# A change to a kernel

A Trainium2 kernel in Tile for eight cores. Each change is traced through the code before it is run; then its result is given, and at the end why.

## The inputs

From the reference program:

~~~python
kernel_name = 'mk_adaln_d1_jaxref_r4_3e44fa'
_drawn_inputs = setup_float32
def setup_float32(seed: int=0):
    np.random.seed(seed)
    _w = jnp.asarray
    def _L0_attn_setup():
        import jax, jax.numpy as jnp
        import numpy as np
        DIM = 256
        HEADS = 16
        HEAD_DIM = DIM // HEADS
        ROPE_BASE = 500000.0
        SCALE = HEAD_DIM ** (-0.5)
        def _rope_cos_sin(T, dtype=jnp.float32):
            inv_freq = 1.0 / ROPE_BASE ** (jnp.arange(0, HEAD_DIM, 2, dtype=jnp.float32) / HEAD_DIM)
            t = jnp.arange(T, dtype=jnp.float32)
            freqs = t[:, None] * inv_freq[None, :]
            emb = jnp.concatenate([freqs, freqs], axis=-1)
            return (jnp.cos(emb).astype(dtype), jnp.sin(emb).astype(dtype))
        def _rotate_half(x):
            x1, x2 = jnp.split(x, 2, axis=-1)
            return jnp.concatenate([-x2, x1], axis=-1)
        def _apply_rope(x, cos, sin):
            return x * cos + _rotate_half(x) * sin
        key = jax.random.key(0)
        k1, k2, k3 = jax.random.split(key, 3)
        B, T = (4, 1024)
        x = jax.random.normal(k1, (B, T, DIM), dtype=jnp.float32)
        W_qkv = jax.random.normal(k2, (DIM, 3 * DIM), dtype=jnp.float32) * DIM ** (-0.5)
        W_out = jax.random.normal(k3, (DIM, DIM), dtype=jnp.float32) * DIM ** (-0.5)
        return {'x': x, 'W_qkv': W_qkv, 'W_out': W_out}
    _L0_attn_in = _L0_attn_setup()
    def _L0_ffn_setup():
        import jax, jax.numpy as jnp
        import numpy as np
        E = 8
        K = 2
        CF = 1.25
        key = jax.random.key(0)
        kx, kr, kg, ku, kd = jax.random.split(key, 5)
        D, F = (256, 1024)
        x = jax.random.normal(kx, (4, 512, D), dtype=jnp.float32)
        router_w = 0.02 * jax.random.normal(kr, (E, D), dtype=jnp.float32)
        wg = jax.random.normal(kg, (E, D, F), dtype=jnp.float32) / np.sqrt(D)
        wu = jax.random.normal(ku, (E, D, F), dtype=jnp.float32) / np.sqrt(D)
        wd = jax.random.normal(kd, (E, F, D), dtype=jnp.float32) / np.sqrt(F)
        return {'x': x, 'router_w': router_w, 'wg': wg, 'wu': wu, 'wd': wd}
    _L0_ffn_in = _L0_ffn_setup()
    _L0_c = _w((lambda *s: np.random.randn(*s).astype(np.float32) * 0.05)(2, 256))
    _L0_wmod = _w((lambda *s: np.random.randn(*s).astype(np.float32) * 0.05)(256, 6 * 256) * 256 ** (-0.5))
    _d = {'L0_attn_x': _L0_attn_in['x'], 'L0_attn_W_qkv': _L0_attn_in['W_qkv'], 'L0_attn_W_out': _L0_attn_in['W_out'], 'L0_ffn_router_w': _L0_ffn_in['router_w'], 'L0_ffn_wg': _L0_ffn_in['wg'], 'L0_ffn_wu': _L0_ffn_in['wu'], 'L0_ffn_wd': _L0_ffn_in['wd'], 'L0_c': _L0_c, 'L0_wmod': _L0_wmod}
    _x0 = _d['L0_attn_x']
    _d['L0_attn_x'] = jax.random.normal(jax.random.fold_in(jax.random.key(0), 1), (2, 2048, 256), dtype=_x0.dtype)
    del _x0
    return _d
def setup_float32(seed=0):
    import zlib
    import numpy as np
    out = dict(_drawn_inputs(seed))
    spreads = {}
    factors = {'L0_attn_W_qkv': 7.195, 'L0_attn_W_out': 6.558}
    for name, (base, spread) in spreads.items():
        noise = np.random.default_rng([zlib.crc32(name.encode()), seed]).standard_normal(out[name].shape)
        drawn = base * np.exp(spread * noise) if base else spread * noise
        out[name] = jnp.asarray(drawn.astype(out[name].dtype))
    for name, factor in factors.items():
        out[name] = (out[name] * factor).astype(out[name].dtype)
    return out
def setup_inputs():
    return {k: jnp.asarray(v).astype(jnp.bfloat16) for k, v in setup_float32(0).items()}
~~~

## The kernel

This version passes the check below. Parts that the changes do not touch are left out, as marked.

~~~python
import numpy as np
import ml_dtypes
import concourse.bass as bass
from concourse import mybir
from concourse.libnrt import CoreAddress, get_dma_mask_from_physical, logical_to_physical_core_id
BF = mybir.dt.bfloat16
F32 = mybir.dt.float32
U32 = mybir.dt.uint32
I32 = mybir.dt.int32
I16 = mybir.dt.int16
AF = mybir.ActivationFunctionType
ALU = mybir.AluOpType
AX = mybir.AxisListType
G8 = [list(range(8))]
CORES = ("core_a", "core_b", "hbm")
CAP = 640
NTH = 16
NPASS = 5
BIG = 1024.0
MAGIC = 2.0 ** 23
INC0 = 3 * 16 + 4 * 8
def input_shard_spec():
    return {
        "L0_attn_x": ("core_a", ("core_b", "hbm"), None),
        "L0_c": ("core_a", None),
        "L0_ffn_wg": (CORES, None, None),
        "L0_ffn_wu": (CORES, None, None),
        "L0_ffn_wd": (CORES, None, None),
    }
def _const_bf():
    p = np.arange(128)
    ident = np.eye(128)
    upper = (p[:, None] < p[None, :]).astype(np.float64)
    ones = np.ones((128, 128))
    blk = (p[:, None] // 16 == p[None, :] // 16).astype(np.float64)
    iota = np.broadcast_to(p[None, :], (128, 128))
    tcol = np.broadcast_to(np.concatenate([np.repeat(np.arange(4), 8), np.full(32, 3)])[None, :], (128, 64))
    return np.concatenate([ident, upper, ones, blk, iota, tcol], 1).astype(ml_dtypes.bfloat16)
def _const_f32():
    p = np.arange(128)
    ident = np.eye(128)
    prow = p[:, None].astype(np.float64)
    thr = np.broadcast_to(np.arange(1, NTH + 1)[None, :], (128, NTH))
    i8 = np.broadcast_to(np.arange(8)[None, :], (128, 8))
    i5 = np.broadcast_to(np.arange(5)[None, :], (128, 5))
    c1 = np.broadcast_to((np.arange(8)[None, :] * 4 + np.arange(4)[:, None] + 1).reshape(1, 32), (128, 32))
    lo = np.broadcast_to(np.array([0, 0, 1, 2, 3])[None, :], (128, 5))
    hi = np.broadcast_to(np.array([2, 2, 2, 3, 3])[None, :], (128, 5))
    return np.concatenate([ident, prow, thr, i8, i5, c1, lo, hi], 1).astype(np.float32)
def _const_core():
# ... lines 51 to 57 left out
    for r in range(8):
# ... lines 59 to 62 left out
        cT = np.tile(c.T, (8, 1)) * 0.25
        sT = np.tile(s.T, (8, 1)) * 0.25
# ... lines 65 to 67 left out
def kernel(tc, ins, outs):
    nc = tc.nc
    V, S, P, T = nc.vector, nc.scalar, nc.gpsimd, nc.tensor
# ... lines 71 to 76 left out
    hall = nc.dram_tensor("hall", [4096, 256], BF)
    ag = nc.dram_tensor("ag", [5120, 256], BF)
    pool_cm = tc.sbuf_pool(name="sb", bufs=1)
    ps_cm = tc.psum_pool(name="ps", bufs=8)
    with pool_cm as sb, ps_cm as ps:
        def st(shape, dt, name, bufs=None):
            return sb.tile(shape, dt, name=name) if bufs is None else sb.tile(shape, dt, name=name, bufs=bufs)
        def bank(dt=F32, n=512):
            return ps.tile([128, n], dt, tag="bk", name="bk")
# ... lines 86 to 116 left out
        nc.sync.dma_start(out=wd[:], in_=ins["L0_ffn_wd"][0].rearrange("(k p) n -> p k n", p=128))
        ident, upper, ones, blk, iota = (cbf[:, i * 128:(i + 1) * 128] for i in range(5))
        identf = cf[:, 0:128]
        prow = cf[:, 128:129]
# ... lines 121 to 136 left out
        def warm(n, src=None):
            pw = bank()
            for _ in range(n):
                T.matmul(pw[:], wz[:, 0:128], wz[:] if src is None else src, start=True, stop=True)
        warm(10)
        epsb = st([128, 1], F32, "epsb")
# ... lines 143 to 150 left out
        def stats1(t):
            V.bn_stats(stt1[:, t, :], x[:, t, :])
            V.bn_aggr(mv1[:, t, :], stt1[:, t, :])
        def rstd1(h):
            hs = slice(2 * h, 2 * h + 2)
            S.activation(rs1[:, hs], mv1[:, hs, 1], AF.Ln, bias=epsb[:])
            S.activation(rs1[:, hs], rs1[:, hs], AF.Exp, scale=-0.5)
# ... lines 158 to 173 left out
        srep = st([128, 4, 128], BF, "srep")
        P.tensor_copy(srep[:], hl[:].rearrange("p k h -> p (k h)").unsqueeze(2).to_broadcast([128, 4, 128]))
        def mod_T(mT, cols):
            for i, c in enumerate(cols):
                for k in range(2):
                    for h in range(2):
                        T.matmul(mT[:, i:i + 1], wmod[:, k, c:c + 128], hl[:, k, h:h + 1], start=(k + h == 0), stop=(k + h == 2))
# ... lines 181 to 203 left out
        base = st([128, 4, 32], BF, "base")
        P.tensor_scalar(base[:, 0, :], prow.to_broadcast([128, 32]), -128.0, None, op0=ALU.add)
        P.tensor_copy(base[:, 1, :], c1)
        i5x = st([128, 5, 32], BF, "i5x")
        P.tensor_copy(i5x[:], i5.unsqueeze(2).to_broadcast([128, 5, 32]))
        jx = [st([128, NTH, 32], I16, f"jx{i}") for i in range(3)]
        thr_x = thr_m.unsqueeze(2).to_broadcast([128, NTH, 32])
        P.tensor_scalar(jx[0][:], thr_x, float(NTH ** 2), None, op0=ALU.mult)
        P.tensor_scalar(jx[1][:], thr_x, float(NTH), None, op0=ALU.mult)
# ... lines 213 to 255 left out
        def krope(u):
            us = slice(2 * u, 2 * u + 2)
            k4 = ksb[:, us, :].rearrange("p t (h d) -> p t h d", d=16)
            a4 = kt1[:, us, :].rearrange("p t (h d) -> p t h d", d=16)
            b4 = kt2[:, us, :].rearrange("p t (h d) -> p t h d", d=16)
            V.tensor_tensor(b4[:, :, :, 0:8], k4[:, :, :, 8:16], sink[:, us, 0:8].unsqueeze(2).to_broadcast([128, 2, 16, 8]), op=ALU.mult)
            V.tensor_tensor(b4[:, :, :, 8:16], k4[:, :, :, 0:8], sink[:, us, 8:16].unsqueeze(2).to_broadcast([128, 2, 16, 8]), op=ALU.mult)
            V.tensor_tensor(a4, k4, cosk[:, us, :].unsqueeze(2).to_broadcast([128, 2, 16, 16]), op=ALU.mult)
            V.tensor_tensor(kt1[:, us, :], kt1[:, us, :], kt2[:, us, :], op=ALU.add)
            V.tensor_scalar(kt2[:, us, :], kt1[:, us, :], 0.0, None, op0=ALU.min)
        def kexp(u):
            us = slice(2 * u, 2 * u + 2)
            S.activation(kt2[:, us, :], kt2[:, us, :], AF.Exp)
        def kmax(u):
            us = slice(2 * u, 2 * u + 2)
            V.tensor_scalar(kt1[:, us, :], kt1[:, us, :], 0.0, None, op0=ALU.max)
        def kfeat(u):
            us = slice(2 * u, 2 * u + 2)
            V.tensor_tensor(kft[:, us, :], kt1[:, us, :], kt2[:, us, :], op=ALU.add)
# ... lines 275 to 323 left out
        bds = st([128, 2, 8], BF, "bds")
        V.tensor_tensor(bds[:], kvs[:, :, 16:17].to_broadcast([128, 2, 8]), blk[:, 0:128:16].unsqueeze(1).to_broadcast([128, 2, 8]), op=ALU.mult)
        V.tensor_tensor(qf[:, 1, :], qa[:, 1, :], qt[:, 1, :], op=ALU.add)
        for g in range(2):
            V.tensor_tensor(bdk[:, g, :].rearrange("p (h v) -> p h v", v=16), kvs[:, g, 0:16].unsqueeze(1).to_broadcast([128, 8, 16]),
                            blk.rearrange("p (h v) -> p h v", v=16), op=ALU.mult)
        V.scalar_tensor_tensor(gab[:, 0:256], gab[:, 0:256], 0.25, pgs[:, 0:256], op0=ALU.max, op1=ALU.mult)
        wog = st([128, 2, 256], BF, "wog")
        P.tensor_tensor(wog[:], wo[:], gab[:, 0:256].unsqueeze(1).to_broadcast([128, 2, 256]), op=ALU.mult)
        S.copy(modc[:, 4:6], mT2[:, 0:2])
        S.activation(modc[:, 6:8], mT2[:, 2:4], AF.Identity, bias=1.0)
# ... lines 335 to 342 left out
        sbr = st([128, 2, 128], BF, "sbr")
        P.tensor_copy(sbr[:], modc[:, 4:6].unsqueeze(2).to_broadcast([128, 2, 128]))
        sbbc = st([128, 256], BF, "sbbc")
        cbbc = st([128, 256], BF, "cbbc")
# ... lines 347 to 361 left out
        def pa(t):
            return pas[t][:, 0:256]
        pd = bank()
        for t in range(4):
            for g in range(2):
                T.matmul(pd[:, t * 16 + g * 8:t * 16 + g * 8 + 8], qf[:, g, t * 128:(t + 1) * 128], bds[:, g, :], start=True, stop=True)
        pns = [bank(), bank()]
        def pn(t):
            return pns[t // 2][:, (t % 2) * 256:(t % 2) * 256 + 256]
        for t in range(4):
            for g in range(2):
                T.matmul(pn(t)[:, g * 128:(g + 1) * 128], qf[:, g, t * 128:(t + 1) * 128], bdk[:, g, :], start=True, stop=True)
        rden = st([128, 64], F32, "rden")
        V.tensor_scalar(rden[:], pd[:, 0:64], 1e-6, None, op0=ALU.max)
# ... lines 376 to 384 left out
        def rec(t):
            V.reciprocal(rden[:, t * 16:(t + 1) * 16], rden[:, t * 16:(t + 1) * 16])
        rec(0)
        for t in range(4):
            if t < 3:
                rec(t + 1)
            V.tensor_tensor(o_[:, t, :].rearrange("p (h v) -> p h v", v=16), pn(t).rearrange("p (h v) -> p h v", v=16),
                            rden[:, t * 16:(t + 1) * 16].unsqueeze(2).to_broadcast([128, 16, 16]), op=ALU.mult)
        def oTr(t):
            pt = bank(BF, 1024)
            for g in range(2):
                T.transpose(pt[:, g * 128:(g + 1) * 128], o_[:, t, g * 128:(g + 1) * 128], ident)
            S.copy(oT[:, t].rearrange("p g c -> p (g c)"), pt[:, 0:256])
        def wout(t):
            pas.append(bank())
            T.matmul(pa(t), ident, x[:, t, :], start=True, stop=False)
            for g in range(2):
                T.matmul(pa(t), oT[:, t, g, :], wog[:, g, :], start=False, stop=(g == 1))
        oTr(0)
        oTr(1)
# ... lines 405 to 416 left out
        def stats2(t):
            V.bn_stats(stt2[:, t, :], pa(t))
            V.bn_aggr(mv2[:, t, :], stt2[:, t, :])
        def rstd2(h):
            hs = slice(2 * h, 2 * h + 2)
            S.activation(rs2[:, hs], mv2[:, hs, 1], AF.Ln, bias=epsb[:])
            S.activation(rs2[:, hs], rs2[:, hs], AF.Exp, scale=-0.5)
        def norm2(t):
            V.tensor_scalar(h2n[:, t, :], x1[:, t, :], mv2[:, t, 0:1], rs2[:, t:t + 1], op0=ALU.subtract, op1=ALU.mult)
        pl = bank()
        def router(t):
            pt = bank(BF, 1024)
            for k in range(2):
                T.transpose(pt[:, k * 128:(k + 1) * 128], h2n[:, t, k * 128:(k + 1) * 128], ident)
            return pt
        def logits(t):
            for k in range(2):
                T.matmul(pl[:, t * 8:(t + 1) * 8], h2T[:, t, k, :], rTs[:, k, :], start=(k == 0), stop=(k == 1))
        def hcopy(t, pt):
            S.copy(h2T[:, t].rearrange("p k c -> p (k c)"), pt[:, 0:256])
# ... lines 437 to 459 left out
        pts.append(router(3))
        V.tensor_copy(h2T[:, 3].rearrange("p k c -> p (k c)"), pts[3][:, 0:256])
        logits(2)
        logits(3)
        S.activation(rabs[:], gabs[:], AF.Ln)
        S.activation(rabs[:], rabs[:], AF.Exp, scale=-1.0)
        lg = st([128, 4, 8], F32, "lg")
        V.tensor_tensor(lg[:], pl[:, 0:32].rearrange("p (t e) -> p t e", t=4), tie[:].unsqueeze(1).to_broadcast([128, 4, 8]), op=ALU.add)
        mx = st([128, 4, 8], F32, "mx")
        for t in range(4):
            V.max(mx[:, t, :], lg[:, t, :])
        ex = st([128, 4, 9], F32, "ex")
        V.tensor_tensor(ex[:, :, 0:8], lg[:], mx[:, :, 0:1].to_broadcast([128, 4, 8]), op=ALU.subtract)
        V.tensor_tensor(ex[:, :, 8], mx[:, :, 1], mx[:, :, 0], op=ALU.subtract)
        S.activation(ex[:], ex[:], AF.Exp)
        msk = st([128, 4, 8], F32, "msk")
        V.tensor_tensor(msk[:], lg[:], mx[:, :, 1:2].to_broadcast([128, 4, 8]), op=ALU.is_ge)
        den = st([128, 4], F32, "den")
        p12 = st([128, 4], F32, "p12")
        V.tensor_reduce(den[:], ex[:, :, 0:8], axis=AX.X, op=ALU.add)
        V.tensor_scalar(p12[:], ex[:, :, 8], 1.0, None, op0=ALU.add)
        V.scalar_tensor_tensor(den[:], den[:], 1e-6, p12[:], op0=ALU.mult, op1=ALU.add)
        V.tensor_tensor(msk[:], msk[:], ex[:, :, 0:8], op=ALU.mult)
        V.reciprocal(den[:], den[:])
        wsel = st([128, 8, 4], F32, "wsel")
        V.tensor_tensor(wsel[:].rearrange("p e t -> p t e"), msk[:], den[:].unsqueeze(2).to_broadcast([128, 4, 8]), op=ALU.mult)
        w_r = st([128, 8, 4], F32, "w_r")
        with tc.collective(replica_groups=G8, shared_outs=[w_r[:]], sems=1, stream="w") as cc:
            inc = cc.remote_dma_broadcast_einops(w_r[:], wsel[:], remote_sem=cc.sems[0], rearrange="R p S f -> S p R f")
            cc.wait_inc(cc.sems[0], inc, acquire=[w_r[:]])
        order.__exit__(None, None, None)
        iotax = st([128, 128, 32], BF, "iotax")
        z0 = st([128, 1], F32, "z0")
        P.tensor_scalar(z0[:], w_r[:, 0, 0:1], 0.0, None, op0=ALU.mult)
        for cq in range(4):
            S.activation(iotax[:, :, cq * 8:cq * 8 + 8], iota.unsqueeze(2).to_broadcast([128, 128, 8]), AF.Identity, bias=z0[:])
        ev = st([128, 4, 8, 256], BF, "ev")
        scn = st([128, 65], F32, "scn")
        zer = st([128, 64], F32, "zer")
        P.memset(zer[:], 0.0)
        P.memset(scn[:, 0:1], 0.0)
        P.tensor_tensor(h2b[:], h2n[:], cbbc[:].unsqueeze(1).to_broadcast([128, 4, 256]), op=ALU.mult)
        P.tensor_tensor(h2b[:, :, 1:256], h2b[:, :, 1:256], sbbc[:, 1:256].unsqueeze(1).to_broadcast([128, 4, 255]), op=ALU.add)
        sb0 = st([128, 1], F32, "sb0")
        P.tensor_scalar(sb0[:], w_r[:, 0, 0:1], 0.0, sbbc0[:], op0=ALU.mult, op1=ALU.add)
        P.tensor_scalar(h2b[:, :, 0], h2b[:, :, 0], sb0[:], None, op0=ALU.add)
        with tc.collective(replica_groups=G8, shared_outs=[hall[:, :]], sems=1, stream="h") as cc:
            inc = cc.remote_dma_broadcast_einops(hall[:, :], h2b[:], remote_sem=cc.sems[0], repeat="R p t d -> S (R t p) d")
            cc.wait_inc(cc.sems[0], inc, acquire=[hall[:, :]])
        rgate = st([128, 256], F32, "rgate")
        x1g = st([128, 4, 256], F32, "x1g")
        P.tensor_scalar(rabs[:], rabs[:], z0[:], None, op0=ALU.add)
        P.tensor_tensor(rgate[:], rabs[:], pgs[:, 256:512], op=ALU.mult)
        P.tensor_tensor(x1g[:], x1[:], rgate[:].unsqueeze(1).to_broadcast([128, 4, 256]), op=ALU.mult)
        order2 = tc.manual_schedule(engines={mybir.EngineType.PE, mybir.EngineType.DVE})
        order2.__enter__()
        wt = w_r[:].rearrange("p r t -> p t r")
        b4 = base[:].rearrange("p a (t r) -> p a t r", t=4)
        key = st([128, 32], I32, "key")
        dig = [st([128, 32], I16, f"dig{i}") for i in range(NPASS)]
        rem = [st([128, 32], F32, f"rem{i}") for i in range(3)]
        wpos = st([128, 32], BF, "wpos")
        tot = st([128, 1], F32, "tot")
        slk = st([128, 2], F32, "slk")
        sdiag = st([128, 128], BF, "sdiag")
        pw_ = bank()
        pp = bank()
        V.tensor_scalar(key[:].rearrange("p (t r) -> p t r", t=4), wt, float(NTH ** NPASS), None, op0=ALU.mult)
        V.tensor_scalar(dig[0][:], key[:], -127.5, 1.0 / 256, op0=ALU.add, op1=ALU.mult)
        gap = [[lambda: V.tensor_scalar(wpos[:].rearrange("p (t r) -> p t r", t=4), wt, 0.0, None, op0=ALU.is_gt),
                lambda: T.matmul(pw_[:, 0:32], ones, wpos[:], start=True, stop=True)],
               [lambda: V.tensor_reduce(tot[:], pw_[:, 0:32], axis=AX.X, op=ALU.add),
                lambda: V.tensor_scalar(slk[:, 0:1], tot[:], -0.25, MAGIC + CAP / 4, op0=ALU.mult, op1=ALU.add),
                lambda: V.tensor_scalar(slk[:, 1:2], slk[:, 0:1], -MAGIC, 0.0, op0=ALU.add, op1=ALU.max)],
               [lambda: V.tensor_copy(b4[:, 2], wt),
                lambda: V.tensor_scalar(sdiag[:], ident, slk[:, 1:2], None, op0=ALU.mult)],
               [lambda: V.tensor_tensor(b4[:, 3], wt, b4[:, 2], op=ALU.subtract)],
               []]
        for i in range(NPASS):
            cmp_ = st([128, NTH, 32], BF, "cmp", 2)
            pc = bank()
            jt = jx[(0, 1, 2, 1, 2)[i]]
            if i == 4:
                T.matmul(pp[:, 0:64], sdiag[:], tcol, start=True, stop=False)
            for c0, c1_ in ((0, 12), (12, 32)):
                V.tensor_tensor(cmp_[:, :, c0:c1_], dig[i][:, c0:c1_].unsqueeze(1).to_broadcast([128, NTH, c1_ - c0]), jt[:, :, c0:c1_], op=ALU.is_ge)
            for j in range(8):
                T.matmul(pc[:, 0:4 * NTH], ones, cmp_[:, :, 4 * j:4 * j + 4], start=(j == 0), stop=(j == 7))
            for g_ in gap[i]:
                g_()
            cnt = st([128, NTH], F32, "cnt", 2)
            V.tensor_reduce(cnt[:], pc[:, 0:4 * NTH].rearrange("p (b a) -> p b a", b=NTH), axis=AX.X, op=ALU.add)
            kj = st([128, NTH], F32, "kj", 2)
            kk = st([128, 1], F32, "kk", 2)
            V.tensor_scalar(kj[:], cnt[:], float(CAP) + 0.5, 0.0, op0=ALU.is_gt, op1=ALU.add, accum_out=kk[:])
            kx = kk[:].to_broadcast([128, 32])
            if i in (0, 1, 3):
                V.scalar_tensor_tensor(dig[i + 1][:], kx, -float(NTH ** (2 - i) if i < 2 else NTH), dig[i][:], op0=ALU.mult, op1=ALU.add)
            if i < 3:
                V.scalar_tensor_tensor(rem[i][:], kx, -float(NTH ** (4 - i)), (key if i == 0 else rem[i - 1])[:], op0=ALU.mult, op1=ALU.add)
            if i == 2:
                V.tensor_scalar(dig[3][:], rem[2][:], -1.0, 300.0, op0=ALU.max, op1=ALU.min)
        gb16 = st([128, 2, 32], BF, "gb16")
        V.tensor_scalar(gb16[:, 0, :], dig[4][:], kk[:], None, op0=ALU.is_gt)
        V.scalar_tensor_tensor(gb16[:, 1, :], dig[4][:], kk[:], wpos[:], op0=ALU.is_equal, op1=ALU.mult)
        gflat = gb16[:].rearrange("p a c -> p (a c)")
        pp2 = bank()
        T.matmul(pp2[:, 0:64], ones, gflat, start=True, stop=True)
        T.matmul(pp[:, 0:64], upper, gflat, start=False, stop=True)
        V.tensor_tensor_scan(scn[:, 1:65], pp2[:, 0:64], zer[:], 0.0, op0=ALU.add, op1=ALU.add)
        ab = st([128, 2, 32], F32, "ab")
        V.scalar_tensor_tensor(ab[:].rearrange("p a c -> p (a c)"), scn[:, 0:64], -BIG, pp[:, 0:64], op0=ALU.add, op1=ALU.add)
        V.tensor_tensor(ab[:], ab[:], gb16[:], op=ALU.mult)
        posi = st([128, 3, 32], I16, "posi")
        V.scalar_tensor_tensor(posi[:, 0, :], ab[:, 0, :], BIG, ab[:, 1, :], op0=ALU.add, op1=ALU.add)
        V.tensor_scalar(posi[:, 2, :], posi[:, 0, :], 7, None, op0=ALU.logical_shift_right)
        V.tensor_scalar(posi[:, 1, :], posi[:, 0, :], 127, None, op0=ALU.bitwise_and)
        pst = st([128, 8, 4], I32, "pst")
        S.copy(pst[:].rearrange("p r t -> p t r"), posi[:, 0, :].rearrange("p (t r) -> p t r", t=4))
        A = st([128, 128, 32], BF, "A")
        oh5 = st([128, 5, 32], BF, "oh5")
        pay = st([128, 4, 5, 32], BF, "pay")
        pi = bank()
        def build(eng, q):
            cs = slice(q * 8, min(q * 8 + 8, 32 - NP_))
            eng.tensor_tensor(A[:, :, cs], iotax[:, :, cs], posi[:, 1, cs].unsqueeze(1).to_broadcast([128, 128, cs.stop - cs.start]), op=ALU.is_equal)
        NP_ = 4
        posf = st([128, NP_], F32, "posf")
        V.tensor_copy(posf[:], posi[:, 1, 32 - NP_:32])
        Ap = st([128, NP_, 128], BF, "Ap")
        for c in range(NP_):
            P.tensor_scalar(Ap[:, c, :], iota, posf[:, c:c + 1], None, op0=ALU.is_equal)
        V.tensor_tensor(oh5[:], i5x[:], posi[:, 2, :].unsqueeze(1).to_broadcast([128, 5, 32]), op=ALU.is_equal)
        V.tensor_tensor(pay[:], oh5[:].unsqueeze(1).to_broadcast([128, 4, 5, 32]), base[:].unsqueeze(2).to_broadcast([128, 4, 5, 32]), op=ALU.mult)
        build(V, 0)
        build(V, 1)
        build(V, 2)
        build(V, 3)
        for c in range(32):
            T.matmul(pi[:, 0:20], A[:, :, c] if c < 32 - NP_ else Ap[:, c - 32 + NP_, :], pay[:, :, :, c].rearrange("p a b -> p (a b)"), start=(c == 0), stop=(c == 31))
        warm(6)
        inv = st([128, 4, 5], F32, "inv")
        V.tensor_copy(inv[:, 0, :], pi[:, 0:5])
        idg = st([128, 5], I32, "idg")
        V.scalar_tensor_tensor(idg[:], pi[:, 5:10], 128.0, inv[:, 0, :], op0=ALU.mult, op1=ALU.add)
        V.tensor_copy(inv[:, 1:4, :], pi[:, 5:20].rearrange("p (a b) -> p a b", b=5))
        gidx = idg[:].bitcast(U32)
        wsl = st([128, 5], F32, "wsl")
        V.tensor_tensor(wsl[:], inv[:, 2, :], inv[:, 3, :], op=ALU.add)
        emp = st([128, 5], F32, "emp")
        info = st([128, 6], F32, "info")
        info_r = st([128, 8, 6], F32, "info_r")
        tile_of = st([128, 5], I32, "tile_of")
        late = st([128, 5], F32, "late")
        late_h = st([128, 5], F32, "late_h")
        late_t = st([128, 1], F32, "late_t")
        late_s = st([128, 1], BF, "late_s")
        flag = st([128, 1], I32, "flag")
        V.tensor_scalar(emp[:], inv[:, 1, :], 0.5, 8192.0, op0=ALU.is_lt, op1=ALU.mult)
        V.tensor_scalar(tile_of[:], idg[:], 7, 3, op0=ALU.logical_shift_right, op1=ALU.bitwise_and)
        V.scalar_tensor_tensor(info[:, 0:5], inv[:, 1, :], 128.0, inv[:, 0, :], op0=ALU.mult, op1=ALU.add)
        V.tensor_tensor(late[:], tile_of[:], lo_t, op=ALU.is_lt)
        V.tensor_tensor(late_h[:], tile_of[:], hi_t, op=ALU.is_gt)
        V.tensor_tensor(info[:, 0:5], info[:, 0:5], emp[:], op=ALU.add)
        V.tensor_tensor(late[:], late[:], late_h[:], op=ALU.add)
        V.scalar_tensor_tensor(late[:], inv[:, 1, :], 0.5, late[:], op0=ALU.is_gt, op1=ALU.mult)
        V.tensor_reduce(info[:, 5:6], late[:], axis=AX.X, op=ALU.add)
        order2.__exit__(None, None, None)
        hg = [st([128, 256], BF, f"hg{c}") for c in range(5)]
        for c in range(5):
            P.indirect_dma_start(out=hg[c][:], out_offset=None, in_=hall[:, :],
                                 in_offset=bass.IndirectOffsetOnAxis(ap=gidx[:, c:c + 1], axis=0),
                                 bounds_check=4095, oob_is_err=False)
        hgT = st([128, 2, 640], BF, "hgT")
        act = st([128, 8, 640], BF, "act")
        yo = [st([128, 256], BF, f"yo{c}") for c in range(5)]
        acc = st([128, 2, 8, 256], BF, "acc")
        pos_r = st([128, 8, 4], I32, "pos_r")
        sg = [st([128, 256], F32, f"sg{i}") for i in range(4)]
        nsg = [0]
        def load_T(c):
            pt = bank(BF, 1024)
            for k in range(2):
                T.transpose(pt[:, k * 128:(k + 1) * 128], hg[c][:, k * 128:(k + 1) * 128], ident)
            (V.tensor_copy if c == 0 else S.copy)(hgT[:, :, c * 128:(c + 1) * 128], pt[:, 0:256].rearrange("p (k s) -> p k s", k=2))
        def gate_up(f, c0, c1_):
            a, b = c0 * 128, c1_ * 128
            p12_ = bank() if b - a <= 256 else None
            n = b - a
            for h, w in enumerate((wg, wu)):
                for k in range(2):
                    T.matmul(p12_[:, h * 256:h * 256 + n], w[:, k, f * 128:(f + 1) * 128], hgT[:, k, a:b], start=(k == 0), stop=(k == 1))
            s_ = sg[nsg[0] % 4]
            nsg[0] += 1
            S.activation(s_[:, 0:n], p12_[:, 0:n], AF.Silu)
            V.tensor_tensor(act[:, f, a:b], s_[:, 0:n], p12_[:, 256:256 + n], op=ALU.mult)
        def down(c):
            py = bank()
            for f in range(8):
                T.matmul(py[:, 0:256], act[:, f, c * 128:(c + 1) * 128], wd[:, f, :], start=(f == 0), stop=(f == 7))
            V.tensor_scalar(yo[c][:], py[:, 0:256], wsl[:, c:c + 1], None, op0=ALU.mult)
        pcq = st([128, 8, 4], I32, "pcq")
        row = st([128, 4, 8], F32, "row")
        rowx = st([128, 4, 8], F32, "rowx")
        rmin = st([128, 2, 4], F32, "rmin")
        tix = st([128, 2, 4], I32, "tix")
        tixu = tix[:].bitcast(U32)
        tkl = st([128, 3, 8], F32, "tkl")
        oh = st([128, 3, 8, 128], BF, "oh")
        ysum = st([128, 256], F32, "ysum")
        PAIRS = ((3, 0), (3, 1), (4, 1))
        def token_rows():
            V.tensor_scalar(pcq[:], pos_r[:], 7, None, op0=ALU.logical_shift_right)
            rv = row[:].rearrange("p t e -> p e t")
            V.scalar_tensor_tensor(rv, pcq[:], 896.0, pos_r[:], op0=ALU.mult, op1=ALU.add)
            V.scalar_tensor_tensor(row[:], i8.unsqueeze(1).to_broadcast([128, 4, 8]), 128.0, row[:], op0=ALU.mult, op1=ALU.add)
            V.tensor_reduce(rmin[:, 0, :], row[:], axis=AX.X, op=ALU.min)
            V.tensor_tensor(rowx[:], row[:], rmin[:, 0, :].unsqueeze(2).to_broadcast([128, 4, 8]), op=ALU.is_equal)
            V.scalar_tensor_tensor(rowx[:], rowx[:], 8192.0, row[:], op0=ALU.mult, op1=ALU.add)
            V.tensor_reduce(rmin[:, 1, :], rowx[:], axis=AX.X, op=ALU.min)
            V.tensor_copy(tix[:], rmin[:])
        def local_ids():
            for i, (c, b) in enumerate(PAIRS):
                V.tensor_scalar(tkl[:, i, :], info_r[:, :, c], ccf[:, b:b + 1], None, op0=ALU.subtract)
        def one_hot(i, e):
            V.tensor_scalar(oh[:, i, e, :], iota, tkl[:, i, e:e + 1], None, op0=ALU.is_equal)
        def token_gather(t, j, n):
            P.indirect_dma_start(out=gg[:, t, j, :], out_offset=None, in_=ag[0:n * 1024, :],
                                 in_offset=bass.IndirectOffsetOnAxis(ap=tixu[:, j, t:t + 1], axis=0),
                                 bounds_check=n * 1024 - 1, oob_is_err=False)
        out_v = out.rearrange("b s d -> (b s) d").rearrange("(r t p) d -> t p r d", t=4, p=128)
        y = st([128, 4, 256], BF, "y")
        with tc.collective(replica_groups=G8, shared_outs=[acc[:], ev[:], ag[:, :], info_r[:], pos_r[:]], sems=13, stream="c") as cc:
            def exchange(c):
                if c < 3:
                    dst, pat = ag[c * 1024:(c + 1) * 1024, :], "R p d -> S (R p) d"
                else:
                    dst, pat = acc[:, c - 3], "R p d -> S p R d"
                inc = cc.remote_dma_broadcast_einops(dst, yo[c][:], remote_sem=cc.sems[c if c < 4 else 12], repeat=pat, local_sem=cc.sems[9])
                cc.wait_inc(cc.sems[c if c < 4 else 12], inc, acquire=[dst])
            pcs = {}
            def residual(t):
                pcs[t] = bank()
                T.matmul(pcs[t][:, 0:256], identf, x1g[:, t, :], start=True, stop=False)
            def experts(t, i, stop):
                for e in range(8):
                    T.matmul(pcs[t][:, 0:256], oh[:, i, e, :], acc[:, PAIRS[i][0] - 3, e, :], start=False, stop=(stop and e == 7))
            def gathered(t):
                for j in range(2):
                    T.matmul(pcs[t][:, 0:256], ident, gg[:, t, j, :], start=False, stop=(j == 1))
            def finish(t):
                V.tensor_tensor(y[:, t, :], pcs[t][:, 0:256], gab[:, 256:512], op=ALU.mult)
            def combine_v(t):
                V.tensor_tensor(ysum[:], gg[:, t, 0, :], gg[:, t, 1, :], op=ALU.add)
                V.tensor_tensor(ysum[:], ysum[:], gab[:, 256:512], op=ALU.mult)
                V.tensor_tensor(y[:, t, :], ysum[:], x1[:, t, :], op=ALU.add)
            def peer(arm):
                rank = arm.logical % 8
                me = logical_to_physical_core_id(arm.logical, arm.node_id_4)
                root = logical_to_physical_core_id(arm.logical - rank, arm.node_id_4)
                return rank, CoreAddress.from_physical(root), get_dma_mask_from_physical(me, root)
            def send(t, rank, dst, mask):
                cc.remote_dma(ev[:, t, rank, :], y[:, t, :], remote_sem=cc.sems[4 + t], pid=dst.pnc, routing_id=dst.rid,
                              dma_engine_mask=mask, local_sem=cc.sems[8])
            def store(tiles, last):
                for arm in tc.SwitchCoreId([mybir.EngineType.Pool, mybir.EngineType.SP], n=128):
                    rank, dst, mask = peer(arm)
                    if rank == 0:
                        cc.wait_entry_barrier(synchronizes=[])
                        for t in tiles:
                            cc.wait_inc(cc.sems[4 + t], INC0, acquire=[ev[:, t, 1:8, :]])
                            nc.sync.dma_start(out=out_v[t, :, 0, :], in_=y[:, t, :])
                            nc.sync.dma_start(out=out_v[t, :, 1:8, :], in_=ev[:, t, 1:8, :])
                    else:
                        for t in tiles:
                            send(t, rank, dst, mask)
                        if last:
                            cc.wait_inc(cc.sems[8], 4 * bin(mask).count("1"), acquire_for_writing=[y[:]], block_collective=True)
            order3 = tc.manual_schedule(engines={mybir.EngineType.PE, mybir.EngineType.DVE, mybir.EngineType.Activation, mybir.EngineType.Pool})
            order3.__enter__()
            inc = cc.remote_dma_broadcast_einops(pos_r[:], pst[:], remote_sem=cc.sems[11], rearrange="R p S f -> S p R f", local_sem=cc.sems[9])
            cc.wait_inc(cc.sems[11], inc, acquire=[pos_r[:]])
            inc = cc.remote_dma_broadcast_einops(info_r[:], info[:], remote_sem=cc.sems[10], repeat="R p f -> S p R f", local_sem=cc.sems[9])
            cc.wait_inc(cc.sems[10], inc, acquire=[info_r[:]])
            load_T(0)
            warm(1)
            for c in range(5):
                for f in range(8):
                    gate_up(f, c, c + 1)
                    if c < 4 and f == 3:
                        load_T(c + 1)
                    if c and f == 1:
                        down(c - 1)
                        exchange(c - 1)
                        if c == 3:
                            token_gather(0, 1, 2)
                            token_gather(1, 0, 3)
                        if c == 4:
                            token_gather(1, 1, 3)
                            token_gather(2, 0, 3)
                            token_gather(2, 1, 3)
                    if c == 1 and f == 3:
                        token_rows()
                    if c == 1 and f == 5:
                        local_ids()
                    if c == 2 and f == 6:
                        token_gather(0, 0, 2)
                    if c in (2, 3) and f >= 2 and f % 2 == 0:
                        for k in range(4):
                            n = (c - 2) * 12 + (f // 2 - 1) * 4 + k
                            one_hot(n // 8, n % 8)
                    if c == 4 and f == 3:
                        V.tensor_reduce(late_t[:], info_r[:, :, 5], axis=AX.X, op=ALU.add)
                        V.tensor_copy(late_s[:], late_t[:])
                    if c == 4 and f == 5:
                        combine_v(0)
            down(4)
            exchange(4)
            combine_v(1)
            residual(2)
            experts(2, 0, False)
            pl_ = bank()
            T.matmul(pl_[:, 0:1], ones, late_s[:], start=True, stop=True)
            V.tensor_copy(flag[:], pl_[:, 0:1])
            store((0, 1), False)
            residual(3)
            experts(3, 1, False)
            gathered(2)
            finish(2)
            experts(3, 2, True)
            finish(3)
            order3.__exit__(None, None, None)
            store((2, 3), True)
            cc.wait_inc(cc.sems[9], 7 * nc.gpsimd.remote_dma_broadcast_local_sem_inc, acquire_for_writing=[pst[:], info[:]] + [o[:] for o in yo], block_collective=True)
        redo = nc.values_load(flag[0:1, 0:1], engines=[mybir.EngineType.Pool, mybir.EngineType.SP, mybir.EngineType.PE, mybir.EngineType.DVE], min_val=0, max_val=1 << 20)
        with tc.If(redo > 0):
            with tc.collective(replica_groups=G8, shared_outs=[ag[:, :], ev[:]], sems=6, stream="r") as cr:
                for c in (3, 4):
                    dst = ag[c * 1024:(c + 1) * 1024, :]
                    inc = cr.remote_dma_broadcast_einops(dst, yo[c][:], remote_sem=cr.sems[c - 3], repeat="R p d -> S (R p) d")
                    cr.wait_inc(cr.sems[c - 3], inc, acquire=[dst])
                for t in range(4):
                    for j in range(2):
                        token_gather(t, j, 5)
                for t in range(4):
                    residual(t)
                    gathered(t)
                    finish(t)
                    inc = cr.remote_dma_broadcast_einops(ev[:, t], y[:, t, :], remote_sem=cr.sems[2 + t], repeat="R p d -> S p R d")
                    cr.wait_inc(cr.sems[2 + t], inc, acquire=[ev[:, t]])
                    nc.sync.dma_start(out=out_v[t], in_=ev[:, t])
~~~

## The check

Each version is built for the chip and then run in the instruction-level simulator with its race detector on. The run must end, and the outputs must be finite and agree with the reference within bounds. A version can fail by a data race, a semaphore race, a deadlock, NaN or inf, wrong values, a read of memory that it has not written, or a refusal by the build. The simulator fills memory that was never written with NaN and refuses most reads of bytes that still belong to an earlier tile. Tile gives a tile its slot at its first write; tiles of one tag take their slots in the order in which the code first writes them, while other ready work may be reordered; a deadlock over slots is found when the kernel is built. The race detector takes semaphore waits and drains, with what follows from them, as order. Queue order serves between TensorE's matmuls and transposes, except in the row-tile case below; on another engine it does not order a compute instruction's write after an earlier compute instruction's read, whatever the distance. It also counts as data races, when nothing orders them, two engines on one PSUM bank and 32-partition quadrant, reads included; two matmuls from different row tiles of one tiling mode into one bank and quadrant; and two Pool instructions in which different Q7 cores both read or both write the same 16 partitions, the cores being counted from each operand's start partition. A wait on an engine's compute instruction covers its earlier compute instructions. Most reads of SBUF or PSUM bytes last written under another tensor's name are refused, padding included.

## Change 1, to the kernel above

~~~diff
--- before.py
+++ after.py
@@ -657,32 +657,43 @@
             py = bank()
             for f in range(8):
                 T.matmul(py[:, 0:256], act[:, f, c * 128:(c + 1) * 128], wd[:, f, :], start=(f == 0), stop=(f == 7))
-            V.tensor_scalar(yo[c][:], py[:, 0:256], wsl[:, c:c + 1], None, op0=ALU.mult)
+            if c < 4:
+                S.mul(yo[c][:], py[:, 0:256], wsl[:, c:c + 1])
+            else:
+                V.tensor_scalar(yo[c][:], py[:, 0:256], wsl[:, c:c + 1], None, op0=ALU.mult)
         pcq = st([128, 8, 4], I32, "pcq")
         row = st([128, 4, 8], F32, "row")
         rowx = st([128, 4, 8], F32, "rowx")
         rmin = st([128, 2, 4], F32, "rmin")
         tix = st([128, 2, 4], I32, "tix")
         tixu = tix[:].bitcast(U32)
-        tkl = st([128, 3, 8], F32, "tkl")
-        oh = st([128, 3, 8, 128], BF, "oh")
+        tkl = st([128, 3, 8], BF, "tkl")
+        oh = st([128, 3, 128, 8], BF, "oh")
         ysum = st([128, 256], F32, "ysum")
         PAIRS = ((3, 0), (3, 1), (4, 1))
         def token_rows():
+            rv = row[:].rearrange("p t e -> p e t")
             V.tensor_scalar(pcq[:], pos_r[:], 7, None, op0=ALU.logical_shift_right)
-            rv = row[:].rearrange("p t e -> p e t")
+            yield
             V.scalar_tensor_tensor(rv, pcq[:], 896.0, pos_r[:], op0=ALU.mult, op1=ALU.add)
+            yield
             V.scalar_tensor_tensor(row[:], i8.unsqueeze(1).to_broadcast([128, 4, 8]), 128.0, row[:], op0=ALU.mult, op1=ALU.add)
+            yield
             V.tensor_reduce(rmin[:, 0, :], row[:], axis=AX.X, op=ALU.min)
+            yield
             V.tensor_tensor(rowx[:], row[:], rmin[:, 0, :].unsqueeze(2).to_broadcast([128, 4, 8]), op=ALU.is_equal)
+            yield
             V.scalar_tensor_tensor(rowx[:], rowx[:], 8192.0, row[:], op0=ALU.mult, op1=ALU.add)
+            yield
             V.tensor_reduce(rmin[:, 1, :], rowx[:], axis=AX.X, op=ALU.min)
+            yield
             V.tensor_copy(tix[:], rmin[:])
-        def local_ids():
+            yield
             for i, (c, b) in enumerate(PAIRS):
                 V.tensor_scalar(tkl[:, i, :], info_r[:, :, c], ccf[:, b:b + 1], None, op0=ALU.subtract)
-        def one_hot(i, e):
-            V.tensor_scalar(oh[:, i, e, :], iota, tkl[:, i, e:e + 1], None, op0=ALU.is_equal)
+            yield
+        def one_hot(i):
+            V.tensor_tensor(oh[:, i], iotax[:, :, 0:8], tkl[:, i, :].unsqueeze(1).to_broadcast([128, 128, 8]), op=ALU.is_equal)
         def token_gather(t, j, n):
             P.indirect_dma_start(out=gg[:, t, j, :], out_offset=None, in_=ag[0:n * 1024, :],
                                  in_offset=bass.IndirectOffsetOnAxis(ap=tixu[:, j, t:t + 1], axis=0),
@@ -703,7 +714,7 @@
                 T.matmul(pcs[t][:, 0:256], identf, x1g[:, t, :], start=True, stop=False)
             def experts(t, i, stop):
                 for e in range(8):
-                    T.matmul(pcs[t][:, 0:256], oh[:, i, e, :], acc[:, PAIRS[i][0] - 3, e, :], start=False, stop=(stop and e == 7))
+                    T.matmul(pcs[t][:, 0:256], oh[:, i, :, e], acc[:, PAIRS[i][0] - 3, e, :], start=False, stop=(stop and e == 7))
             def gathered(t):
                 for j in range(2):
                     T.matmul(pcs[t][:, 0:256], ident, gg[:, t, j, :], start=False, stop=(j == 1))
@@ -743,6 +754,7 @@
             cc.wait_inc(cc.sems[10], inc, acquire=[info_r[:]])
             load_T(0)
             warm(1)
+            rows = token_rows()
             for c in range(5):
                 for f in range(8):
                     gate_up(f, c, c + 1)
@@ -756,32 +768,30 @@
                             token_gather(1, 0, 3)
                         if c == 4:
                             token_gather(1, 1, 3)
+                            store((0,), False)
                             token_gather(2, 0, 3)
-                            token_gather(2, 1, 3)
-                    if c == 1 and f == 3:
-                        token_rows()
-                    if c == 1 and f == 5:
-                        local_ids()
+                    if c == 1:
+                        next(rows)
+                    if c == 2 and f == 0:
+                        next(rows)
                     if c == 2 and f == 6:
                         token_gather(0, 0, 2)
-                    if c in (2, 3) and f >= 2 and f % 2 == 0:
-                        for k in range(4):
-                            n = (c - 2) * 12 + (f // 2 - 1) * 4 + k
-                            one_hot(n // 8, n % 8)
-                    if c == 4 and f == 3:
+                    if (c, f) in ((2, 3), (2, 6), (3, 3)):
+                        one_hot((c - 2) * 2 + f // 6)
+                    if c == 3 and f == 6:
                         V.tensor_reduce(late_t[:], info_r[:, :, 5], axis=AX.X, op=ALU.add)
                         V.tensor_copy(late_s[:], late_t[:])
-                    if c == 4 and f == 5:
+                    if c == 4 and f == 3:
                         combine_v(0)
             down(4)
             exchange(4)
+            token_gather(2, 1, 3)
             combine_v(1)
             residual(2)
             experts(2, 0, False)
             pl_ = bank()
             T.matmul(pl_[:, 0:1], ones, late_s[:], start=True, stop=True)
             V.tensor_copy(flag[:], pl_[:, 0:1])
-            store((0, 1), False)
             residual(3)
             experts(3, 1, False)
             gathered(2)
@@ -789,7 +799,7 @@
             experts(3, 2, True)
             finish(3)
             order3.__exit__(None, None, None)
-            store((2, 3), True)
+            store((1, 2, 3), True)
             cc.wait_inc(cc.sems[9], 7 * nc.gpsimd.remote_dma_broadcast_local_sem_inc, acquire_for_writing=[pst[:], info[:]] + [o[:] for o in yo], block_collective=True)
         redo = nc.values_load(flag[0:1, 0:1], engines=[mybir.EngineType.Pool, mybir.EngineType.SP, mybir.EngineType.PE, mybir.EngineType.DVE], min_val=0, max_val=1 << 20)
         with tc.If(redo > 0):
~~~

### Trace

1. The diff, hunk by hunk.
 - `down(c)`: for c < 4 the PSUM evacuation of `py` into `yo[c]` moves from DVE to `S.mul` with scalar `wsl[:, c:c+1]`. c = 4 stays on DVE.
 - `tkl` becomes BF. `oh` becomes [128, 3, 128, 8].
 - `token_rows` becomes a generator that also holds the old `local_ids` loop.
 - `one_hot(i)` becomes one `tensor_tensor` over `iotax[:, :, 0:8]`.
 - `experts` reads `oh[:, i, :, e]`.
 - `rows = token_rows()` is created before the loop.
 - In the loop, `store((0,), False)` is added at (c, f) = (4, 1), and `token_gather(2, 1, 3)` leaves that place. `next(rows)` calls replace the old ones, the one-hots run at (2,3), (2,6), (3,3), `late_t` moves to (3,6), and `combine_v(0)` moves from (4,5) to (4,3).
 - After the loop, `token_gather(2, 1, 3)` follows `exchange(4)`, and `store((0, 1), False)` is gone.
 - The last store becomes `store((1, 2, 3), True)`.

2. `S.mul(yo[c][:], py[:, 0:256], wsl[:, c:c + 1])`. ScalarE may read PSUM and write SBUF, and the Trainium skill's ScalarE page allows a `[128,1]` pointer operand as scale. `wsl` is F32, written by DVE before `order2` ends. `py` is a fresh `bk` bank with one reader, so DVE and ACT do not share it. `yo[c]` has the same reader, `exchange(c)`, traced after it. Nothing is lost here.

3. Does the generator run out or run late? Its segments are: 1 `pcq`, 2 `rv`, 3 `row` plus i8·128, 4 first min, 5 `rowx` equality, 6 `rowx` plus 8192, 7 second min, 8 `tix`, 9 the three `tkl` writes, each followed by a `yield`. At c = 1, f = 0 to 7 gives eight calls, segments 1 to 8. At (2, 0) the ninth call writes `tkl` and stops at the last `yield`, so no StopIteration arises. `tix` is written at (1,7), before the first reader, `token_gather(0, 0, 2)` at (2,6). `pos_r` and `info_r` are acquired by waits traced before the loop. The order is complete.

4. One-hots. At (2,3): 0·2 + 3//6 = 0. At (2,6): 0 + 1 = 1. At (3,3): 2 + 0 = 2. So i = 0, 1, 2, each once, all after `tkl` at (2,0). Operand shapes: `oh[:, i]` is [128, 128, 8], `iotax[:, :, 0:8]` is [128, 128, 8], and `tkl[:, i, :]` broadcasts to the same. `iotax` columns 0 to 7 are written by the `cq = 0` activation, holding 0 to 127 plus `z0`, which is 0. Those values are exact in BF.

5. Does BF `tkl` give false matches? Its value is `info_r` minus a core offset, an integer. Integers up to 256 in magnitude are exact in bf16, and a larger one rounds to 256 or more, or stays negative; so none lands on 0 to 127 by rounding. Empty slots carry +8192 and stay far away. The matmul reads `oh[:, i, :, e]`, partition 128 by 128 columns at a step of 8 elements, which is a legal one-free-dim pattern; element [p, m, e] equals the old [p, e, m]. The values agree.

6. `late_t` at (3,6) needs only `info_r`; `late_s` is read after the loop. `token_gather(2, 1, 3)` still precedes `gathered(2)`, and reads `ag[0:3072]`, filled by exchanges 0 to 2. Both hold.

7. Semaphore counts. `sems[8]` is awaited at `4 * bin(mask).count("1")`; sends are 1 (t = 0) plus 3 (t = 1, 2, 3) = 4. On rank 0, `sems[4 + t]` is awaited once for each t. The count is intact.

8. The position of `store((0,), False)`. What does it read, and who has written it by then? On rank 0 it issues `nc.sync.dma_start(out=out_v[t, :, 0, :], in_=y[:, t, :])` with t = 0. On ranks 1 to 7 it calls `send`, which reads `y[:, t, :]` with t = 0. Writers of `y`: `y = st([128, 4, 256], BF, "y")` allocates only; `finish(t)` writes t = 2 and 3 after the loop; `combine_v(t)` writes `y[:, t, :]`. `combine_v(0)` is called under `if c == 4 and f == 3`.

9. The trips by hand. (4,0): `gate_up`. (4,1): `gate_up`, then `down(3)`, `exchange(3)`, `token_gather(1,1,3)`, `store((0,))`, `token_gather(2,0,3)`. (4,2): `gate_up`. (4,3): `gate_up`, then `combine_v(0)`. So the store of tile 0 is traced two trips ahead of the only instruction that writes `y[:, 0, :]`.

10. Could the schedule put the write first anyway? Tile derives dependencies from traced accesses in program order. With the read traced first, the relation between store and `combine_v(0)` is write-after-read: at best the write is held behind the read, never the read behind the write. No other writer of `y` comes earlier, and no earlier call of `combine_v` exists. So the DMA takes `y[:, 0, :]` before any byte of `y` was written; indeed at that point no instruction has given `y` its slot, since the slot comes with the first write.

11. Consequences. Nothing stores tile 0 again in this path: the last store covers 1, 2, 3, so the stale row would stay in `out` unless the redo branch ran. There is a second fault at the same place on ranks 1 to 7: `acquire_for_writing=[y[:]]` for the sends is traced only in the last store, while `combine_v(0)` writes `y[:, 0, :]` after the send was issued; a send still in flight and that write would meet. That comes after the unwritten read.

12. `store((1, 2, 3), True)` reads y[1] from `combine_v(1)` and y[2], y[3] from `finish`, all traced before it. That one is sound.

13. Weighing: generator, one-hots, ScalarE evacuation and counts all close. The certain fault is that `store((0,), False)` at (4,1) reads `y[:, 0, :]` while `combine_v(0)` at (4,3) is its first writer. It holds on every core and every schedule. The forecast is a refused read of never-written memory; NaN in `out` or a build refusal of the unallocated tile are the less likely faces of the same fault, and the send race of step 11 ranks behind.

Verdict before the run: it reads memory that it has not written, or goes out of bounds (chance of passing: 3 in 100).

### Result

The version read memory that it had not written, or went out of bounds.

~~~text
concourse.bass_interp.WorkerFailure: Worker process crashed during simulation: 1 (exit code 1)
Worker 1 raised RuntimeError: Attempt to read data for sbuf tensor y_859 (id: 173) accessed memory that's uninitialized
~~~

## Trying a fix

Steps 8 to 10 found it: worker 1's unwritten tensor `y_859` is `y`, which `store((0,), False)` at (4,1) reads before `combine_v(0)` at (4,3) writes it. The store must follow that write; moving it keeps `combine_v(0)` in its new place.

~~~diff
--- before.py
+++ after.py
@@ -769,5 +769,4 @@
                         if c == 4:
                             token_gather(1, 1, 3)
-                            store((0,), False)
                             token_gather(2, 0, 3)
                     if c == 1:
@@ -784,4 +783,5 @@
                     if c == 4 and f == 3:
                         combine_v(0)
+                        store((0,), False)
             down(4)
             exchange(4)
~~~

The store now follows the only write of `y[:, 0, :]` before the redo branch, so both the copy on rank 0 and the sends read written bytes, and the send race of step 11 is gone. Four sends on `sems[8]` remain. The new risk is the core switch standing before `exchange(4)` inside the manual schedule; the passing version already had one there, after that exchange. A fault hidden by the early stop is the larger doubt. Chance of passing: 82 in 100.

The patched version passed the check.

The pass confirms that tile 0 is written before the copy or the send reads it; the patched version was not run on a chip. It cures the fault with no added order beyond the needed one, and gives up the two trips by which the store was early. Moving `combine_v(0)` up before the store at (4,1) is another place, since both its gathers are traced by (3,1). The run tested no other hunk alone.

## Why change 1 failed

The rule that decides the case: Tile orders accesses as traced, so a read traced before its writer does not wait for it, and the later write could only be held behind the read. It comes from how Tile tracks accesses. The original kernel was protected by calling `store((0, 1), False)` after both `combine_v` calls.

By the code a chip would be harmed too (not run): tile 0 would be stored from whatever bytes lay in SBUF, and the output would keep them unless the redo branch ran.

The trace in hindsight. The forecast before the run of change 1 was right, for the right cause; steps 8 to 10 decided it. Step 9 is false in calling `combine_v(0)` "the only instruction that writes `y[:, 0, :]`": under `redo > 0` the loop `for t in range(4)` calls `finish(t)`, so `finish(0)` writes it too. Step 8's list of the writers of `y` leaves that call out too. That writer is later, so the finding stands. Step 2 names `exchange(c)` as the reader of `yo[c]`; for c = 3 the broadcast under `redo > 0` reads it too, also after the write, so nothing changes.

The counts in steps 3, 4 and 7 recount correctly: nine segments, one-hots 0, 1 and 2, four sends.

The second fault in step 11, the write of tile 0 meeting a send in flight, is absent from the patched version: there `combine_v(0)` is traced before the send, and `finish(0)` follows the count on `cc.sems[8]`. The pass supports in the simulator the ScalarE evacuation and bf16 one-hots.

To carry over. When a read, such as a store or a send, is moved earlier in Tile code, find for each slice it reads the write that makes the value it must carry, and check that this write is still traced before the read; in an unrolled loop, compare the trips.
